# A change to a kernel

A Trainium2 kernel in raw Bass. Each change is traced through the code before it is run; then its result is given, and at the end why.

## The inputs

The reference program's inputs, by name, type and shape:

~~~text
x: float32 [128, 32, 512]
itok_B_78_3631: int32 [128]
itok_B_0_15: int32 [128]
itok_B_2_6: int32 [128]
L0_cond_log_dt: float32 [32]
L0_cond_C: float32 [32, 64, 2]
L0_cond_log_A_real: float32 [32, 64]
L0_cond_A_imag: float32 [32, 64]
L0_cond_D: float32 [32]
L1_cond_weights: float32 [16, 32, 32]
L2_cond_weights: float32 [16, 32, 32]
L3_cond_W_gate: float32 [1376, 512]
L3_cond_W_up: float32 [1376, 512]
L3_cond_W_down: float32 [512, 1376]
L3_cond_A_gate: float32 [1, 16, 16, 512]
L3_cond_B_gate: float32 [1, 16, 1376, 16]
L3_cond_A_up: float32 [1, 16, 16, 512]
L3_cond_B_up: float32 [1, 16, 1376, 16]
L3_cond_A_down: float32 [1, 16, 16, 1376]
L3_cond_B_down: float32 [1, 16, 512, 16]
~~~

## The kernel

This version passes the check below. Parts that the changes do not touch are left out, as marked.

~~~python
import math
from contextlib import ExitStack
import concourse.bass as bass
from concourse import mybir
ALU = mybir.AluOpType
ACT = mybir.ActivationFunctionType
F32 = mybir.dt.float32
F32R = mybir.dt.float32r
I32 = mybir.dt.int32
SP, ACTE = mybir.EngineType.SP, mybir.EngineType.Activation
B, C, T = 128, 32, 512
NS = 64
NCOND = 16
F = 1376
NA, RANK = 16, 16
P = 128
KT = T // P
FT = -(-F // P)
FTAIL = F - (FT - 1) * P
FP = FT * P
UI, UN = 32, T // 32
GB = P // C
NG = 2
BB = NG * GB
TB = BB * C
NBLK = B // BB
WGU = 2 * KT * FP
TN = GB * C
NT = B // GB
PAIRS = ((8, 11), (0, 4), (4, 8))
FW = {q: min(b * P, F) - a * P for q, (a, b) in enumerate(PAIRS)}
NAG = 2 * GB * RANK
KW = 2 * F + NAG
OFF_U = F + NAG
NAD = GB * RANK
DW = NAD + T + NAD
DH = (NAD + T) // 2
WA, WAD, WB, WBD = RANK * 2 * KT, RANK * FT, FT * 2 * P, T
WDJ = ((0, 4), (4, 8), (8, 11))
NW = 2 * KT + len(WDJ)
ROUND = 12582912.0
PIC = 3.1415925
# ... lines 43 to 46 left out
K_ID, K_BLK = 0, 128
K_N = 384
K_T, K_PU, K_PV, K_S = 0, 512, 528, 560
K_PN = 568
NTP = 4
NUW = 6
NWE, NUE = 6, 10
NW_KF, NW_T, NW_MLP = 4, 40, 30
UCOLS, VCOLS = C * UN, C * UI
X_SB = UCOLS
X_SBH = UCOLS + C
X_V = UCOLS + 2 * C
X_COS = X_V + VCOLS
X_CB = X_COS + UCOLS
X_N = X_CB + C
def cond_resid_kernel(nc, xT, x, lens, idx, ssm, dskip, cst, cstp, w1t, w2, wall, ta, tad, tb, tbd, out):
    kpad = nc.dram_tensor("kpad", (C, P + T), F32, kind="Internal").ap()
    x1p = nc.dram_tensor("x1p", (B * C, T), F32, kind="Internal").ap()
    tm_d = nc.dram_tensor("tm_d", (NCOND, C, 2, C), F32, kind="Internal").ap()
    x1p_bct = x1p.rearrange("(b c) t -> b c t", c=C)
    ctx = ExitStack()
    with ctx:
        def sem(name):
            return ctx.enter_context(nc.semaphore(name))
        def sbin(stack):
            return lambda name, shape, dt=F32: stack.enter_context(nc.sbuf_tensor(name, shape, dt))
        ps = ctx.enter_context(nc.psum_tensor("ps", [P, 8, 512], F32))
        gub = [ps[:, n, :] for n in range(4)]
        atp = ps[:, 4, :]
        misc = ps[:, 5, :]
        acc = [ps[:, 6 + n, 0:DH] for n in range(2)]
# ... lines 78 to 80 left out
        def split_buffers(name, shape):
            hi = sbin(ctx)(name + "_hi", shape, F32R)
            with ExitStack() as raw_only:
                raw = sbin(raw_only)(name + "_raw", shape)
            return hi, raw, sbin(ctx)(name + "_lo", shape, F32R)
        sb = sbin(ctx)
# ... lines 87 to 90 left out
        odd = sb("odd", [P, 1])
        mask4 = sb("mask4", [P, GB])
        wbd = sb("wbd", [P, 2, 2, P], F32R)
        wg_hi, wg_raw, wg_lo = split_buffers("wg", [P, KT, KW])
        with ExitStack() as early:
            ua = sbin(early)("ua", [P, NUW, 2, KT * B])
        wd_hi = sbin(ctx)("wd_hi", [P, FT, DW], F32R)
# ... lines 98 to 102 left out
        sb = sbin(ctx)
        mk = sb("mk", [P, T])
        prep = ExitStack()
        sb = sbin(prep)
        wms = sb("wms", [C, NCOND, 2, C])
        w1s = sb("w1s", [C, NCOND, C])
        w2s = sb("w2s", [C, NCOND, C])
        prep.close()
        sb = sbin(ctx)
        brs = [sb("braw0", [P, 4 * 2 * P])]
        bdraw = sb("bdraw", [P, T])
        mask = sb("mask", [P, GB * RANK])
        agraw = sb("agraw", [P, GB * WA])
        adraw = sb("adraw", [P, GB * WAD])
        x1_hi, xa, x1_lo = split_buffers("x1", [P, T])
        x1s = [x1_hi, x1_lo]
        xb = sb("xb", [P, T])
        prep = ExitStack()
        sb = sbin(prep)
        csp = sb("csp", [P, K_PN])
        pk = sb("pk", [P, 5, C])
# ... lines 124 to 129 left out
        zer = sb("zer", [C, P])
        kf = sb("kf", [UN, C, UI])
        prep.close()
        conv = ExitStack()
        sb = sbin(conv)
        tr = sb("tr", [P, NTP, 2, T])
        yo = sb("yo", [P, 2, 2, T])
        ux = sb("ux", [P, C // 2 - 2 * NUW, 2, KT * B])
        conv.close()
        sb = sbin(ctx)
        brs.append(sb("braw1", [P, 4 * 2 * P]))
        bst = sb("bst", [P, 2, 4 * 2 * P], F32R)
        bdst = sb("bdst", [P, T], F32R)
        x3n = sb("x3n", [P, 2, T])
        x3s = [sb("x3_hi", [P, KT, TN], F32R), sb("x3_lo", [P, KT, TN], F32R)]
        act_t = sb("act_t", [P, T])
        ats = [sb("at_hi", [P, T], F32R), sb("at_lo", [P, T], F32R)]
        tm = sb("tm", [P, 2, P])
        ts2 = [sb("t_hi", [P, 2, P], F32R), sb("t_lo", [P, 2, P], F32R)]
        tdm = sb("tdm", [P, P])
        tds = [sb("td_hi", [P, P], F32R), sb("td_lo", [P, P], F32R)]
        outb = sb("outb", [P, T])
        names = """pk cst cstp small lens w12 zer kf kout wm wms tst tt0 tt1 tt2 tt3 x0
            a1 da dch ph tg kuv kps whi wlo wlv y
            ev yst0 yst1 wz msk
            xin xsum x1hi x1lo wbd x3mm x3n x3t x3hi x3lo
# ... lines 156 to 159 left out
        def at(eng, value):
            return value if isinstance(value, int) else eng.snap(value)
        ident = cs[:, K_ID:K_ID + P]
        tvals = csp[:, K_T:K_T + T]
        def u_pair(q):
            return (ub[:, q] if q < NUW else ua[:, q - NUW] if q < 2 * NUW else ux[:, q - 2 * NUW])
        def load_toeplitz(eng, q):
            src = kpad[2 * q:2 * q + 2, 0:T]
            src = bass.AP(src.tensor, src.offset, [[1, P], [P + T, 2], [1, T]])
            eng.dma_start(tr[:, q % NTP], src).then_inc(s[f"tt{q % NTP}"], 16)
        def load_u(eng, q):
            eng.dma_start(u_pair(q), xT[2 * q:2 * q + 2].rearrange("c p w -> p c w")).then_inc(s[f"u{q}"], 16)
        def entries(engine, i, which, count, lo, hi):
            row = ixs[0:1, bass.ds((i * 2 + which) * BB + lo, hi - lo)]
            _, values = nc.values_load_multi_w_load_instructions(row, engines=(engine,), min_val=0, max_val=count - 1)
            return [bass.ds(v, 1) for v in values]
        pu = csp[:, K_PU:K_PU + UN]
        pv = csp[:, K_PV:K_PV + UI]
        def outer(eng, dst, col, powers, n):
            return eng.tensor_tensor(dst.rearrange("p (h n) -> p h n", n=n),
                                     sm[:, col, :].unsqueeze(2).to_broadcast([P, C, n]),
                                     powers.unsqueeze(1).to_broadcast([P, C, n]), ALU.mult)
        def w_part(gate_up, down, n):
            if n < 2 * KT:
                u, k = n // KT, n % KT
                return gate_up[:, k, u * OFF_U:u * OFF_U + F]
            j0, j1 = WDJ[n - 2 * KT]
            return down[:, j0:j1, NAD:NAD + T]
        def w_hbm(n):
            if n < 2 * KT:
                return wall[:, n * FP:n * FP + F]
            j0, j1 = WDJ[n - 2 * KT]
            return wall[:, WGU + j0 * T:WGU + j1 * T].rearrange("p (j t) -> p j t", t=T)
        def ad_slot(tile, p):
            o = (NAD + T) * p
            return tile[:, :, o:o + NAD]
        def ag_view(tile, u):
            o = F + u * NAD
            return tile[:, :, o:o + NAD].rearrange("p k (b r) -> p k b r", r=RANK)
        def ag_from(u):
            return agraw[:].rearrange("p (b r u k) -> p u k b r", b=GB, u=2, k=KT)[:, u]
        def ad_view(tile, p):
            return ad_slot(tile, p).rearrange("p j (b r) -> p j b r", r=RANK)
        def ad_from():
            return adraw[:].rearrange("p (b r j) -> p j b r", b=GB, j=FT)
        def b_view(p, q):
            n = PAIRS[q][1] - PAIRS[q][0]
            return bst[:, (p + q) % 2, 0:n * 2 * P].rearrange("p (u j f) -> p j u f", u=2, f=P)
        def b_from(p, q):
            n = PAIRS[q][1] - PAIRS[q][0]
            return brs[(p + q) % 2][:, 0:n * 2 * P].rearrange("p (j u f) -> p j u f", u=2, f=P)
        block = ctx.enter_context(nc.Block())
        @block.sync
        def _(sp):
            sp.dma_start(pk[:], ssm).then_inc(s["pk"], 16)
            sp.dma_start(csp[:], cstp).then_inc(s["cstp"], 16)
            sp.dma_start(cs[:], cst[:, 0:P]).then_inc(s["cst"], 16)
            sp.dma_start(w1s[:], w1t).then_inc(s["w12"], 16)
            sp.dma_start(w2s[:], w2).then_inc(s["w12"], 16)
            sp.dma_start(dsk[:], dskip).then_inc(s["small"], 16)
            sp.dma_start(leni[:], lens).then_inc(s["lens"], 16)
            sp.dma_start(ixs[:], idx).then_inc(s["small"], 16)
            def load_w(n):
                sp.dma_start(w_part(wg_raw, wd_raw, n), w_hbm(n)).then_inc(s[f"wl{n}"], 16)
            for n in range(NWE):
                load_w(n)
                load_u(sp, n)
            for q in range(NWE, NUE):
                load_u(sp, q)
            sp.wait_ge(s["wms"], 2)
            sp.dma_start(tm_d.rearrange("s c l d -> c s l d"), wms[:]).then_inc(s["tst"], 16)
            def load_wbd(t, e, p):
                if t is not None:
                    sp.wait_ge(s["x3mm"], t)
                for b in range(GB):
                    p0, p1 = b * C, (b + 1) * C
                    sp.dma_start(wbd[p0:p1, p, :, p0:p1].bitcast(F32), tm_d[e[b]].rearrange("a c l d -> (a c) l d")
                                 ).then_inc(s["wbd"], 16)
            def load_x(t):
                row = at(sp, t * TN)
                sp.wait_ge(s["x3mm"], t)
                sp.dma_start(xa[:], x1p[bass.ds(row, TN), :]).then_inc(s["xin"], 16)
                sp.dma_start(xb[:], x[bass.ds(row, TN), :]).then_inc(s["xin"], 16)
            def load_ag(t, e, first=False):
                if not first:
                    sp.wait_ge(s["aglo"], t)
                for b in range(GB):
                    sp.dma_start(agraw[:, b * WA:(b + 1) * WA], ta[e[b]].rearrange("a p w -> (a p) w")
                                 ).then_inc(s["ag"], 16)
            def load_ad(t, e, first=False):
                if not first:
                    sp.wait_ge(s["adlo"], t)
                for b in range(GB):
                    sp.dma_start(adraw[:, b * WAD:(b + 1) * WAD], tad[e[b]].rearrange("a p w -> (a p) w")
                                 ).then_inc(s["ad"], 16)
            def load_b(t, e, p, q, free=None):
                if free is not None:
                    sp.wait_ge(s["blo"], free)
                    sp.sem_inc(s["bfree"], 1)
                o, w = PAIRS[q][0] * 2 * P, (PAIRS[q][1] - PAIRS[q][0]) * 2 * P
                for b in range(GB):
                    rows = tb[e[b], :, o:o + w].rearrange("a k w -> (a k) w")
                    sp.dma_start(brs[(p + q) % 2][b * 2 * RANK:(b + 1) * 2 * RANK, 0:w],
                                 rows.unsqueeze(1).to_broadcast([RANK, 2, w])).then_inc(s[f"b{(p + q) % 2}"], 16)
            def load_bd(t, e, first=False):
                if not first:
                    sp.wait_ge(s["bdlo"], t)
                for b in range(GB):
                    rows = tbd[e[b]].rearrange("a k w -> (a k) w")
                    sp.dma_start(bdraw[b * 2 * RANK:(b + 1) * 2 * RANK, :],
                                 rows.unsqueeze(1).to_broadcast([RANK, 2, T])).then_inc(s["bd"], 16)
            def store_out(t):
                row = at(sp, t * TN)
                sp.wait_ge(s["evac"], t + 1)
                sp.dma_start(out[bass.ds(row, TN), :], outb[:]).then_inc(s["ost"], 16)
            def tile_io(t, p, here, there, mixes, first=False, last=False):
# ... lines 276 to 280 left out
                    load_ad(t + 1, there)
                    load_wbd(t if not first else None, mixes, 1 - p)
                    load_b(t + 1, there, 1 - p, 0, t * 3 + 2)
                if not first:
                    store_out(t - 1)
                if not last:
                    load_b(t + 1, there, 1 - p, 1, t * 3 + 3)
                    load_bd(t + 1, there)
            def block_io(i, first=False, last=False):
                here = entries(SP, i, 0, NA, 0, BB)
                there = None if last else entries(SP, i + 1, 0, NA, 0, GB)
                mixes = entries(SP, i, 1, NCOND, GB, BB)
                after = None if last else entries(SP, i + 1, 1, NCOND, 0, GB)
                if first:
                    load_b(0, here[0:GB], 0, 1)
                tile_io(i * 2, 0, here[0:GB], here[GB:], mixes, first=first)
                tile_io(i * 2 + 1, 1, here[GB:], there, after, last=last)
            sp.wait_ge(s["kout"], 32)
            for q in range(NTP):
                load_toeplitz(sp, q)
            sp.wait_ge(s["small"], 32)
            sp.wait_ge(s["wz"], 1)
            sp.wait_ge(s["tst"], 16)
            here = entries(SP, 0, 0, NA, 0, GB)
            mixes = entries(SP, 0, 1, NCOND, 0, GB)
            def alongside(q):
                if q < 2 * KT - NWE:
                    load_w(NWE + q)
                if 1 <= q <= C // 2 - NUE:
                    load_u(sp, NUE + q - 1)
                if q == NUW - 1:
                    for n in range(2 * KT, NW):
                        load_w(n)
                if q == NUW + 1:
                    load_wbd(None, mixes, 0)
                    sp.dma_start(xb[:], x[0:TN, :]).then_inc(s["x0"], 16)
                if q == NUW + 2:
                    load_ag(0, here, True)
                if q == NUW + 3:
                    load_b(0, here, 0, 0)
                if q == NUW + 4:
                    load_ad(0, here, True)
                if q == NUW + 5:
                    load_bd(0, here, True)
            def to_tile(c):
                sp.dma_start(xa[c:P:C, :], yo[0:GB, c // 2 % 2, c % 2, :]).then_inc(s["x0"], 16)
            def store_y(q):
                sp.dma_start(x1p_bct[:, 2 * q:2 * q + 2, :], yo[:, q % 2]).then_inc(s[f"yst{q % 2}"], 16)
            for q in range(C // 2 - 2):
                sp.wait_ge(s["ev"], 2 * q + 2)
                store_y(q)
                if q + NTP < C // 2:
                    load_toeplitz(sp, q + NTP)
                alongside(q)
            sp.wait_ge(s["ev"], C - 2)
            store_y(C // 2 - 2)
            to_tile(C - 4)
            to_tile(C - 3)
            sp.wait_ge(s["yst0"], 16 * (C // 4 - 1))
            sp.wait_ge(s["yst1"], 16 * (C // 4 - 1))
            for b in range(GB):
                sp.dma_start(xa[b * C:b * C + C - 4, :], x1p[b * C:b * C + C - 4, :]).then_inc(s["x0"], 16)
            sp.wait_ge(s["ev"], C - 1)
            to_tile(C - 2)
            sp.wait_ge(s["ev"], C)
            to_tile(C - 1)
            store_y(C // 2 - 1)
            sp.wait_ge(s["x0"], 16 * (5 + GB))
            sp.wait_ge(s["yst0"], 16 * C // 4)
            sp.wait_ge(s["yst1"], 16 * C // 4)
            block_io(0, first=True)
            with sp.Fori(1, NBLK - 1) as i:
# ... lines 353 to 357 left out
        def _(pool):
            nc.gpsimd.memset(zer[:], 0.0).then_inc(s["zer"], 1)
            nc.gpsimd.memset(wbd[:].bitcast(F32), 0.0).then_inc(s["wz"], 1)
            def w_low(n):
                pool.wait_ge(s["whi"], n + 1)
                nc.gpsimd.tensor_tensor(w_part(wg_lo, wd_lo, n), w_part(wg_raw, wd_raw, n),
                                        w_part(wg_hi, wd_hi, n).bitcast(F32), ALU.subtract).then_inc(s["wlo"], 1)
            pool.wait_ge(s["kf"], 1)
            for n in (0, 1, 2, 3, 4, 5, 8, 9, 10):
                w_low(n)
            sub = nc.gpsimd.tensor_tensor
            def x_sum(t):
                pool.wait_ge(s["xin"], t * 32)
                sub(xa[:], xa[:], xb[:], ALU.add).then_inc(s["xsum"], 1)
            def x1_low(t):
                pool.wait_ge(s["x1hi"], t + 1)
                sub(x1_lo[:], xa[:], x1_hi[:].bitcast(F32), ALU.subtract).then_inc(s["x1lo"], 1)
            def ag_low(t):
                pool.wait_ge(s["aghi"], t + 1)
                for u in range(2):
                    last = sub(ag_view(wg_lo, u), ag_from(u), ag_view(wg_hi, u).bitcast(F32), ALU.subtract)
                last.then_inc(s["aglo"], 1)
            def ad_low(t, p):
                pool.wait_ge(s["adhi"], t + 1)
                sub(ad_view(wd_lo, p), ad_from(), ad_view(wd_hi, p).bitcast(F32), ALU.subtract).then_inc(s["adlo"], 1)
            def b_low(t, p, q):
                pool.wait_ge(s["bhi"], t * 3 + q + 1)
                v = b_view(p, q)
                sub(v, b_from(p, q), v.bitcast(F32), ALU.subtract).then_inc(s["blo"], 1)
            def bd_low(t):
                pool.wait_ge(s["bdhi"], t + 1)
                sub(bdst[:], bdraw[:], bdst[:].bitcast(F32), ALU.subtract).then_inc(s["bdlo"], 1)
            ag_low(0)
            ad_low(0, 0)
            b_low(0, 0, 0)
            def tile_lows(t, p, last=False):
                if not last:
                    x_sum(t + 1)
                b_low(t, p, 1)
                if not last:
                    ag_low(t + 1)
                    x1_low(t + 1)
                b_low(t, p, 2)
                bd_low(t)
                if not last:
                    ad_low(t + 1, 1 - p)
                    b_low(t + 1, 1 - p, 0)
            with pool.Fori(0, NBLK - 1) as i:
                tile_lows(i * 2, 0)
                tile_lows(i * 2 + 1, 1)
            tile_lows(NT - 2, 0)
            tile_lows(NT - 1, 1, last=True)
        @block.scalar
        def _(act):
            def w_high(chunks):
                for n in chunks:
                    act.wait_ge(s[f"wl{n}"], 16)
                    nc.scalar.activation(w_part(wg_hi, wd_hi, n), w_part(wg_raw, wd_raw, n), ACT.Copy
                                         ).then_inc(s["whi"], 1)
# ... lines 417 to 419 left out
            nc.scalar.activation(sm[:, 4, :], sm[:, 2, :], ACT.Tanh, scale=0.5).then_inc(s["a1"], 1)
            act.wait_ge(s["cstp"], 16)
            for h in range(C):
                last = nc.scalar.activation(ex[:, h, :], csp[:, K_PU:K_PU + UN + UI], ACT.Exp, scale=sm[:, 2, h:h + 1])
# ... lines 424 to 428 left out
            nc.scalar.activation(xs[:, X_V:X_COS], xs[:, X_V:X_COS], ACT.Sin, bias=csp[:, K_S + 3:K_S + 4]
                                 ).then_inc(s["tg"], 1)
            act.wait_ge(s["wm"], 1)
            wm3 = wmp.rearrange("c (s d) -> c s d", d=C)
            nc.scalar.activation(wms[:, :, 0, :].bitcast(F32R), wm3, ACT.Copy).then_inc(s["wms"], 1)
            w_high(range(1, NWE))
            act.wait_ge(s["kf"], 1)
            act.dma_start(kpad[:, P - 1:P - 1 + T].rearrange("h (i j) -> i h j", j=UI), kf[:]).then_inc(s["kout"], 16)
            w_high(range(NWE, 2 * KT))
            act.wait_ge(s["y"], 4 * NUW)
            w_high(range(8, NW))
            copy = nc.scalar.activation
            def x1_high(t):
                act.wait_ge(s["xsum"], t + 1)
                copy(x1_hi[:], xa[:], ACT.Copy).then_inc(s["x1hi"], 1)
            def x3_copy(t, p):
                act.wait_ge(s["x3mm"], t + 1)
                copy(x3n[:, p, :], misc, ACT.Copy).then_inc(s["x3n"], 1)
            def x3_high(t):
                act.wait_ge(s["x3t"], t + 1)
                copy(x3s[0][:].rearrange("p k n -> p (k n)"), misc, ACT.Copy).then_inc(s["x3hi"], 1)
            def ag_high(t, first=False):
                act.wait_ge(s["ag"], (t + 1) * 16 * GB)
                if not first:
                    act.wait_ge(s["la"], t)
                for u in range(2):
                    last = copy(ag_view(wg_hi, u), ag_from(u), ACT.Copy)
                last.then_inc(s["aghi"], 1)
            def ad_high(t, p, free=None):
                act.wait_ge(s["ad"], (t + 1) * 16 * GB)
                if free is not None:
                    act.wait_ge(s["td"], free)
                copy(ad_view(wd_hi, p), ad_from(), ACT.Copy).then_inc(s["adhi"], 1)
            def b_high(t, p, q, free=None):
                slot = (p + q) % 2
                act.wait_ge(s[f"b{slot}"], (t * 3 + q - slot) * 8 * GB + 16 * GB)
                if free is not None:
                    act.wait_ge(s["gu"], free)
                copy(b_view(p, q), b_from(p, q), ACT.Copy, scale=odd[:, 0:1]).then_inc(s["bhi"], 1)
            def bd_high(t, first=False):
                act.wait_ge(s["bd"], (t + 1) * 16 * GB)
                if not first:
                    act.wait_ge(s["accd"], t)
                copy(bdst[:], bdraw[:], ACT.Copy, scale=odd[:, 0:1]).then_inc(s["bdhi"], 1)
            def silu(t, p, q):
                w = FW[q]
                act.wait_ge(s["gu"], t * 3 + q + 1)
                copy(act_t[:, 0:w], gub[2 * ((p + q) % 2)][:, 0:w], ACT.Silu).then_inc(s["silu"], 1)
            def a_high(t, q):
                n = PAIRS[q][1] - PAIRS[q][0]
                act.wait_ge(s["att"], t * 3 + q + 1)
                copy(ats[0][:, 0:n * P], atp[:, 0:n * P], ACT.Copy).then_inc(s["ahi"], 1)
            def t_high(t):
                act.wait_ge(s["tmt"], t + 1)
                copy(ts2[0][:].rearrange("p u n -> p (u n)"), misc[:, 0:2 * P], ACT.Copy).then_inc(s["thi2"], 1)
            def td_high(t):
                act.wait_ge(s["tdt"], t + 1)
                copy(tds[0][:], misc[:, 0:P], ACT.Copy).then_inc(s["tdhi"], 1)
            ag_high(0, True)
            ad_high(0, 0)
            x1_high(0)
            act.wait_ge(s["y"], C)
            act.wait_ge(s["yst0"], 16 * C // 4)
            act.wait_ge(s["yst1"], 16 * C // 4)
            x3_copy(0, 0)
            x3_high(0)
            act.wait_ge(s["msk"], 1)
            b_high(0, 0, 0)
            def tile_act(t, p, first=False, last=False):
                if not first:
                    silu(t - 1, 1 - p, 2)
                    a_high(t - 1, 2)
                t_high(t)
                b_high(t, p, 1, None if first else t * 3)
                silu(t, p, 0)
                if not first:
                    td_high(t - 1)
                a_high(t, 0)
                if not last:
                    ag_high(t + 1)
                    x1_high(t + 1)
                b_high(t, p, 2, t * 3 + 1)
                silu(t, p, 1)
                bd_high(t, first)
                a_high(t, 1)
                if not last:
                    x3_copy(t + 1, 1 - p)
                    ad_high(t + 1, 1 - p, None if first else t)
                    b_high(t + 1, 1 - p, 0, t * 3 + 2)
                    x3_high(t + 1)
# ... lines 519 to 529 left out
        def _(dve):
            chain = [0]
            def link(ins):
                chain[0] += 1
                ins.then_inc(s["dch"], 1)
                dve.wait_ge(s["dch"], chain[0])
            V = nc.vector
            def w_low(n):
                dve.wait_ge(s["whi"], n + 1)
                V.tensor_tensor(w_part(wg_lo, wd_lo, n), w_part(wg_raw, wd_raw, n),
                                w_part(wg_hi, wd_hi, n).bitcast(F32), ALU.subtract).then_inc(s["wlv"], 1)
            def v(n):
                return sm[:, n, :]
            DT, EA, A_, BI, TH = 0, 1, 2, 3, 4
# ... lines 544 to 589 left out
            def pair(n):
                return sm[:, n:n + 2, :]
            def twice(a):
                return a.unsqueeze(1).to_broadcast([P, 2, C])
# ... lines 594 to 620 left out
            link(V.scalar_tensor_tensor(out=v(QQ), in0=v(TI), scalar=sre, in1=v(T2), op0=ALU.mult, op1=ALU.add))
            dve.wait_ge(s["a1"], 2)
            dve.wait_ge(s["tg"], 2)
            V.tensor_tensor(xs[:, X_V:X_COS].rearrange("p (h n) -> p h n", n=UI),
                            xs[:, X_V:X_COS].rearrange("p (h n) -> p h n", n=UI), ex[:, :, UN:UN + UI], ALU.mult)
# ... lines 626 to 630 left out
                                 v(PP).unsqueeze(2).to_broadcast([P, C, UN]), ALU.mult))
            link(V.tensor_tensor(kk[:, 0:UCOLS], kk[:, UCOLS:2 * UCOLS], kk[:, 0:UCOLS], ALU.subtract))
            V.tensor_tensor(us3, us3, ex[:, :, 0:UN], ALU.mult).then_inc(s["kuv"], 1)
            dve.wait_ge(s["wms"], 1)
            V.tensor_tensor(wms[:, :, 1, :].bitcast(F32R), wmp.rearrange("c (s d) -> c s d", d=C),
                            wms[:, :, 0, :], ALU.subtract).then_inc(s["wms"], 1)
            for n in range(2):
                dve.wait_ge(s["kps"], n + 1)
                last = V.tensor_scalar(kf[:].rearrange("i h j -> i (h j)")[:, n * 512:(n + 1) * 512], kp[n], 2.0,
                                       None, ALU.mult)
            link(last)
            dve.wait_ge(s["small"], 32)
            d0 = kf[0:1, :, 0:1].rearrange("i h j -> i (h j)")
            V.tensor_tensor(d0, d0, dsk[:], ALU.add).then_inc(s["kf"], 1)
            link(V.tensor_scalar(atp[:, 2 * P:3 * P], ident, 0.0, None, ALU.mult))
            link(V.tensor_reduce(odd[:], ident.rearrange("p (n e) -> p n e", e=2)[:, :, 1:2], mybir.AxisListType.XY, ALU.add))
            link(V.tensor_reduce(mask4[:], ident.rearrange("p (b e) -> p b e", b=GB), mybir.AxisListType.X, ALU.add))
            V.tensor_scalar(mask[:].rearrange("p (b r) -> p b r", b=GB), mask4[:].unsqueeze(2).to_broadcast([P, GB, RANK]),
                            0.5, None, ALU.mult).then_inc(s["msk"], 1)
            dve.wait_ge(s["msk"], 1)
            for h in range(C):
                q = h // 2
                if h in (10, 12):
                    w_low(NWE + (h - 10) // 2)
                dve.wait_ge(s["y"], h + 1)
                if q >= 2:
                    dve.wait_ge(s[f"yst{q % 2}"], 16 * (q // 2))
                V.tensor_tensor(yo[:, q % 2, h % 2, :], yp[h % 4], mk[:], ALU.mult).then_inc(s["ev"], 1)
            tt = V.tensor_tensor
            def x3_low(t):
                dve.wait_ge(s["x3hi"], t + 1)
                tt(x3s[1][:].rearrange("p k n -> p (k n)"), misc, x3s[0][:].rearrange("p k n -> p (k n)").bitcast(F32),
                   ALU.subtract).then_inc(s["x3lo"], 1)
            def t_mask(t, p):
                dve.wait_ge(s["la"], t + 1)
                dup = [2, NAD, 2]
                tt(tm[:].rearrange("p u (n e) -> p u n e", e=2),
                   gub[2 * (p % 2)][:, FW[0]:FW[0] + NAG].rearrange("p (u n) -> p u n", u=2).unsqueeze(3).to_broadcast([P] + dup),
                   mask[:].unsqueeze(1).unsqueeze(3).to_broadcast([P] + dup), ALU.mult).then_inc(s["tm"], 1)
            def t_low(t):
                dve.wait_ge(s["thi2"], t + 1)
                tt(ts2[1][:].rearrange("p u n -> p (u n)"), misc[:, 0:2 * P],
                   ts2[0][:].rearrange("p u n -> p (u n)").bitcast(F32), ALU.subtract).then_inc(s["tlo2"], 1)
            def act_mul(t, p, q):
                w = FW[q]
                dve.wait_ge(s["silu"], t * 3 + q + 1)
                tt(act_t[:, 0:w], act_t[:, 0:w], gub[2 * ((p + q) % 2) + 1][:, 0:w], ALU.mult).then_inc(s["mul"], 1)
            def a_low(t, q):
                n = PAIRS[q][1] - PAIRS[q][0]
                dve.wait_ge(s["ahi"], t * 3 + q + 1)
                tt(ats[1][:, 0:n * P], atp[:, 0:n * P], ats[0][:, 0:n * P].bitcast(F32), ALU.subtract
                   ).then_inc(s["alo"], 1)
            def td_mask(t, p):
                dve.wait_ge(s["td"], t + 1)
                cols = acc[0][:, 0:NAD] if p == 0 else acc[1][:, DH - NAD:DH]
                dup = [NAD, 2]
                tt(tdm[:].rearrange("p (n e) -> p n e", e=2), cols.unsqueeze(2).to_broadcast([P] + dup),
                   mask[:].unsqueeze(2).to_broadcast([P] + dup), ALU.mult).then_inc(s["tdm"], 1)
            def td_low(t):
                dve.wait_ge(s["tdhi"], t + 1)
                tt(tds[1][:], misc[:, 0:P], tds[0][:].bitcast(F32), ALU.subtract).then_inc(s["tdlo"], 1)
            def out_sum(t, p, stored=None):
                dve.wait_ge(s["accd"], t + 1)
                if stored is not None:
                    dve.wait_ge(s["ost"], stored)
                cut = DH - NAD if p == 0 else DH
                left = acc[0][:, NAD:DH] if p == 0 else acc[0]
                right = acc[1] if p == 0 else acc[1][:, 0:DH - NAD]
                tt(outb[:, 0:cut], left, x3n[:, p, 0:cut], ALU.add)
                tt(outb[:, cut:T], right, x3n[:, p, cut:T], ALU.add).then_inc(s["evac"], 1)
            dve.wait_ge(s["x0"], 16 * (5 + GB))
            tt(xa[:], xa[:], xb[:], ALU.add).then_inc(s["xsum"], 1)
            dve.wait_ge(s["x1hi"], 1)
            tt(x1_lo[:], xa[:], x1_hi[:].bitcast(F32), ALU.subtract).then_inc(s["x1lo"], 1)
            x3_low(0)
            def tile_dve(t, p, first=False, second=False, last=False):
                if not first:
                    act_mul(t - 1, 1 - p, 2)
                t_mask(t, p)
                if not first:
                    a_low(t - 1, 2)
                t_low(t)
                if not first:
                    td_mask(t - 1, 1 - p)
                act_mul(t, p, 0)
                if not first:
                    td_low(t - 1)
                a_low(t, 0)
                if not first:
                    out_sum(t - 1, 1 - p, None if second else (t - 1) * 16)
                act_mul(t, p, 1)
                a_low(t, 1)
                if not last:
                    x3_low(t + 1)
# ... lines 725 to 737 left out
        def _(pe):
# ... lines 739 to 742 left out
            for c in range(NCOND):
# ... lines 744 to 747 left out
                last = mm(o, idc, idc, start=False, stop=True)
            last.then_inc(s["wm"], 1)
            pe.wait_ge(s["kuv"], 1)
            for h in range(C):
# ... lines 752 to 756 left out
            PASSES = ((0, 0), (0, 1), (1, 0))
            def keep_warm(bank, n):
                for _ in range(n):
                    mm(bank[:, 0:2 * P], wg_hi[:, 0, 0:P], wg_hi[:, 0, 0:2 * P], start=True, stop=True)
            pe.wait_ge(s["whi"], 1)
            pe.wait_ge(s["wms"], 2)
            keep_warm(misc, NW_KF)
            pe.wait_ge(s["kf"], 1)
            keep_warm(misc, NW_T)
            for h in range(C):
                q = h // 2
                if h % 2 == 0:
                    pe.wait_ge(s[f"u{q}"], 16)
                    pe.wait_ge(s[f"tt{q % NTP}"], 16 * (q // NTP) + 16)
                if h >= 4:
                    pe.wait_ge(s["ev"], h - 3)
                for c in range(KT):
                    last = mm(yp[h % 4][:, c * P:T], u_pair(q)[:, h % 2, c * P:(c + 1) * P],
# ... lines 775 to 777 left out
            wds = [wd_hi, wd_lo]
            def mix(t, p):
                pe.wait_ge(s["x1hi"], t + 1)
                pe.wait_ge(s["wbd"], (t + 1) * 16 * GB)
                mm(misc, wbd[:, p, 0, :], x1_hi[:], start=True, stop=False)
                mm(misc, wbd[:, p, 1, :], x1_hi[:], start=False, stop=False)
                pe.wait_ge(s["x1lo"], t + 1)
                mm(misc, wbd[:, p, 0, :], x1_lo[:], start=False, stop=True).then_inc(s["x3mm"], 1)
            def x3_turn(t, p):
                pe.wait_ge(s["x3n"], t + 1)
                for k in range(KT):
                    last = nc.tensor.transpose(misc[:, k * P:(k + 1) * P], x3n[:, p, k * P:(k + 1) * P], ident)
                last.then_inc(s["x3t"], 1)
            def chunk(p, q, u):
                bank = gub[2 * ((p + q) % 2) + u]
                w = FW[q]
                o = u * OFF_U + PAIRS[q][0] * P
                n = w + NAG if (q == 0 and u == 0) else w
                for k in range(KT):
                    for a, b in PASSES:
                        last = mm(bank[:, 0:n], x3s[a][:, k, :], wgs[b][:, k, o:o + n],
                                  start=(k == 0 and a + b == 0), stop=False, skip_group_check=True)
                return last
            def lora_b(t, p, q):
                pe.wait_ge(s["blo"], t * 3 + q + 1)
                w = FW[q]
                n = (PAIRS[q][1] - PAIRS[q][0]) * P
                for u in range(2):
                    for a in range(2):
                        last = mm(gub[2 * ((p + q) % 2) + u][:, 0:w], ts2[a][:, u, :],
                                  bst[:, (p + q) % 2, u * n:u * n + w], start=False, stop=(a == 1),
                                  skip_group_check=True)
                last.then_inc(s["gu"], 1)
            def t_turn(t):
                pe.wait_ge(s["tm"], t + 1)
                for u in range(2):
                    last = nc.tensor.transpose(misc[:, u * P:(u + 1) * P], tm[:, u, :], ident)
                last.then_inc(s["tmt"], 1)
            def td_turn(t):
                pe.wait_ge(s["tdm"], t + 1)
                nc.tensor.transpose(misc[:, 0:P], tdm[:], ident).then_inc(s["tdt"], 1)
            def a_turn(t, q):
                pe.wait_ge(s["mul"], t * 3 + q + 1)
                j0, j1 = PAIRS[q]
                for j in range(j0, j1):
                    m = P if j < FT - 1 else FTAIL
                    o = (j - j0) * P
                    last = nc.tensor.transpose(atp[0:m, o:o + P], act_t[:, o:o + m], ident)
                last.then_inc(s["att"], 1)
            def down(t, p, q):
                pe.wait_ge(s["alo"], t * 3 + q + 1)
                j0, j1 = PAIRS[q]
                for j in range(j0, j1):
                    m = P if j < FT - 1 else FTAIL
                    for a, b in PASSES:
                        for h in range(2):
                            o = NAD * p + h * DH
                            last = mm(acc[h], ats[a][0:m, (j - j0) * P:(j - j0 + 1) * P], wds[b][0:m, j, o:o + DH],
                                      start=(q == 0 and j == j0 and a + b == 0), stop=False, skip_group_check=True)
                if q == 2:
                    last.then_inc(s["td"], 1)
            def lora_b_down(t, p):
                pe.wait_ge(s["tdlo"], t + 1)
                pe.wait_ge(s["bdlo"], t + 1)
                cut = DH - NAD if p == 0 else DH
                left = acc[0][:, NAD:DH] if p == 0 else acc[0]
                right = acc[1] if p == 0 else acc[1][:, 0:DH - NAD]
                for a in range(2):
                    mm(left, tds[a][:], bdst[:, 0:cut], start=False, stop=(a == 1), skip_group_check=True)
                    last = mm(right, tds[a][:], bdst[:, cut:T], start=False, stop=(a == 1), skip_group_check=True)
                last.then_inc(s["accd"], 1)
            keep_warm(atp, NW_MLP)
            mix(0, 0)
            keep_warm(atp, 4)
            x3_turn(0, 0)
            keep_warm(atp, 10)
            pe.wait_ge(s["ev"], C)
            pe.wait_ge(s["wlo"], 6)
            pe.wait_ge(s["wlv"], 2)
            def tile_pe(t, p, first=False, last=False):
                pe.wait_ge(s["x3lo"], t + 1)
                pe.wait_ge(s["aglo"], t + 1)
                chunk(p, 0, 0).then_inc(s["la"], 1)
                if not first:
                    a_turn(t - 1, 2)
                chunk(p, 0, 1)
                t_turn(t)
                if not first:
                    down(t - 1, 1 - p, 2)
                pe.wait_ge(s["tlo2"], t + 1)
                lora_b(t, p, 0)
                chunk(p, 1, 0)
                if not first:
                    td_turn(t - 1)
                a_turn(t, 0)
                chunk(p, 1, 1)
                if not first:
                    lora_b_down(t - 1, 1 - p)
                lora_b(t, p, 1)
                chunk(p, 2, 0)
                if not first:
                    pe.wait_ge(s["evac"], t)
                else:
                    pe.wait_ge(s["wlo"], 9)
                pe.wait_ge(s["adlo"], t + 1)
                down(t, p, 0)
                a_turn(t, 1)
                if not last:
                    mix(t + 1, 1 - p)
                chunk(p, 2, 1)
                lora_b(t, p, 2)
                if not last:
                    x3_turn(t + 1, 1 - p)
                down(t, p, 1)
# ... lines 892 to 902 left out
def kernel(**inputs):
# ... lines 904 to 910 left out
    def twice(a):
        return np.concatenate([a.T, a.T], axis=0)
    ssm = np.stack([np.broadcast_to(g["L0_cond_log_dt"], (P, C)), twice(g["L0_cond_log_A_real"]),
                    twice(g["L0_cond_A_imag"]), twice(g["L0_cond_C"][..., 0]), twice(g["L0_cond_C"][..., 1])], axis=1)
    cst = np.zeros((P, K_N), np.float32)
    cst[:, K_ID:K_ID + P] = np.eye(P)
    cst[:, K_BLK:K_BLK + TB] = 0.5 * np.kron(np.eye(BB), np.ones((RANK, C)))
    cstp = np.zeros((P, K_PN), np.float32)
# ... lines 919 to 928 left out
    def hidden(w):
        o = np.zeros((P, KT, FP), np.float32)
        o[:, :, :F] = w.T.reshape(KT, P, F).transpose(1, 0, 2)
        return o.reshape(P, KT * FP)
# ... lines 933 to 956 left out
    for name, a in arrays.items():
        a = np.ascontiguousarray(a)
        feeds["in_" + name] = a
        args.append(nc.dram_tensor("in_" + name, a.shape, mb.dt.from_np(a.dtype), kind="ExternalInput").ap())
    args.append(nc.dram_tensor("out_x", (B * C, T), mb.dt.from_np(np.dtype("float32")), kind="ExternalOutput").ap())
# ... lines 962 to 965 left out
~~~

## The check

Each version is built for the chip and then run in the instruction-level simulator with its race detector on. The run must end, and the outputs must be finite and agree with the reference within bounds. A version can fail by a data race, a semaphore race, a deadlock, NaN or inf, wrong values, a read of memory that it has not written, or a refusal by the build. The simulator fills memory that was never written with NaN and refuses most reads of bytes that still belong to an earlier tile.

## Change 1, to the kernel above

~~~diff
--- before.py
+++ after.py
@@ -51,7 +51,8 @@
 NTP = 4
 NUW = 6
 NWE, NUE = 6, 10
-NW_KF, NW_T, NW_MLP = 4, 40, 30
+NCX, CT = 2, 24
+NW_KF, NW_T = 4, 40
 UCOLS, VCOLS = C * UN, C * UI
 X_SB = UCOLS
 X_SBH = UCOLS + C
@@ -63,6 +64,7 @@
     kpad = nc.dram_tensor("kpad", (C, P + T), F32, kind="Internal").ap()
     x1p = nc.dram_tensor("x1p", (B * C, T), F32, kind="Internal").ap()
     tm_d = nc.dram_tensor("tm_d", (NCOND, C, 2, C), F32, kind="Internal").ap()
+    tm_f = nc.dram_tensor("tm_f", (NCOND, C, C), F32, kind="Internal").ap()
     x1p_bct = x1p.rearrange("(b c) t -> b c t", c=C)
     ctx = ExitStack()
     with ctx:
@@ -91,6 +93,7 @@
         odd = sb("odd", [P, 1])
         mask4 = sb("mask4", [P, GB])
         wbd = sb("wbd", [P, 2, 2, P], F32R)
+        wx = sb("wx", [GB, NCX, P])
         wg_hi, wg_raw, wg_lo = split_buffers("wg", [P, KT, KW])
         with ExitStack() as early:
             ua = sbin(early)("ua", [P, NUW, 2, KT * B])
@@ -105,12 +108,12 @@
         prep = ExitStack()
         sb = sbin(prep)
         wms = sb("wms", [C, NCOND, 2, C])
+        wmf = sb("wmf", [C, NCOND, C])
         w1s = sb("w1s", [C, NCOND, C])
         w2s = sb("w2s", [C, NCOND, C])
         prep.close()
         sb = sbin(ctx)
         brs = [sb("braw0", [P, 4 * 2 * P])]
-        bdraw = sb("bdraw", [P, T])
         mask = sb("mask", [P, GB * RANK])
         agraw = sb("agraw", [P, GB * WA])
         adraw = sb("adraw", [P, GB * WAD])
@@ -137,19 +140,20 @@
         ux = sb("ux", [P, C // 2 - 2 * NUW, 2, KT * B])
         conv.close()
         sb = sbin(ctx)
-        brs.append(sb("braw1", [P, 4 * 2 * P]))
-        bst = sb("bst", [P, 2, 4 * 2 * P], F32R)
-        bdst = sb("bdst", [P, T], F32R)
         x3n = sb("x3n", [P, 2, T])
         x3s = [sb("x3_hi", [P, KT, TN], F32R), sb("x3_lo", [P, KT, TN], F32R)]
+        brs.append(sb("braw1", [P, 4 * 2 * P]))
         act_t = sb("act_t", [P, T])
+        bdst = sb("bdst", [P, T], F32R)
+        bdraw = sb("bdraw", [P, T])
+        bst = sb("bst", [P, 2, 4 * 2 * P], F32R)
         ats = [sb("at_hi", [P, T], F32R), sb("at_lo", [P, T], F32R)]
         tm = sb("tm", [P, 2, P])
         ts2 = [sb("t_hi", [P, 2, P], F32R), sb("t_lo", [P, 2, P], F32R)]
         tdm = sb("tdm", [P, P])
         tds = [sb("td_hi", [P, P], F32R), sb("td_lo", [P, P], F32R)]
         outb = sb("outb", [P, T])
-        names = """pk cst cstp small lens w12 zer kf kout wm wms tst tt0 tt1 tt2 tt3 x0
+        names = """pk cst cstp small lens w12 zer kf kout wm wms tst tt0 tt1 tt2 tt3 x0 xt0 xt1 wx x3h
             a1 da dch ph tg kuv kps whi wlo wlv y
             ev yst0 yst1 wz msk
             xin xsum x1hi x1lo wbd x3mm x3n x3t x3hi x3lo
@@ -179,6 +183,8 @@
             return eng.tensor_tensor(dst.rearrange("p (h n) -> p h n", n=n),
                                      sm[:, col, :].unsqueeze(2).to_broadcast([P, C, n]),
                                      powers.unsqueeze(1).to_broadcast([P, C, n]), ALU.mult)
+        def x3_part(n, h):
+            return x3s[n][:, 2 * h:2 * h + 2, :].rearrange("p k n -> p (k n)")
         def w_part(gate_up, down, n):
             if n < 2 * KT:
                 u, k = n // KT, n % KT
@@ -226,8 +232,9 @@
                 load_u(sp, n)
             for q in range(NWE, NUE):
                 load_u(sp, q)
-            sp.wait_ge(s["wms"], 2)
+            sp.wait_ge(s["wms"], 3)
             sp.dma_start(tm_d.rearrange("s c l d -> c s l d"), wms[:]).then_inc(s["tst"], 16)
+            sp.dma_start(tm_f.rearrange("s c d -> c s d"), wmf[:]).then_inc(s["tst"], 16)
             def load_wbd(t, e, p):
                 if t is not None:
                     sp.wait_ge(s["x3mm"], t)
@@ -281,7 +288,9 @@
                     load_ad(t + 1, there)
                     load_wbd(t if not first else None, mixes, 1 - p)
                     load_b(t + 1, there, 1 - p, 0, t * 3 + 2)
-                if not first:
+                if first:
+                    load_bd(0, here, True)
+                else:
                     store_out(t - 1)
                 if not last:
                     load_b(t + 1, there, 1 - p, 1, t * 3 + 3)
@@ -299,8 +308,8 @@
             for q in range(NTP):
                 load_toeplitz(sp, q)
             sp.wait_ge(s["small"], 32)
-            sp.wait_ge(s["wz"], 1)
-            sp.wait_ge(s["tst"], 16)
+            sp.wait_ge(s["wz"], 3)
+            sp.wait_ge(s["tst"], 32)
             here = entries(SP, 0, 0, NA, 0, GB)
             mixes = entries(SP, 0, 1, NCOND, 0, GB)
             def alongside(q):
@@ -314,38 +323,36 @@
                 if q == NUW + 1:
                     load_wbd(None, mixes, 0)
                     sp.dma_start(xb[:], x[0:TN, :]).then_inc(s["x0"], 16)
+                if q == NUW + 6:
+                    for b in range(GB):
+                        sp.dma_start(wx[b:b + 1, :, b * C:(b + 1) * C], tm_f[mixes[b], C - NCX:C, :]).then_inc(s["wx"], 16)
                 if q == NUW + 2:
                     load_ag(0, here, True)
                 if q == NUW + 3:
                     load_b(0, here, 0, 0)
                 if q == NUW + 4:
                     load_ad(0, here, True)
-                if q == NUW + 5:
-                    load_bd(0, here, True)
             def to_tile(c):
-                sp.dma_start(xa[c:P:C, :], yo[0:GB, c // 2 % 2, c % 2, :]).then_inc(s["x0"], 16)
+                sp.dma_start(xa[c:P:C, :], yo[0:GB, c // 2 % 2, c % 2, :]).then_inc(s[f"xt{c // 2 % 2}"], 16)
             def store_y(q):
                 sp.dma_start(x1p_bct[:, 2 * q:2 * q + 2, :], yo[:, q % 2]).then_inc(s[f"yst{q % 2}"], 16)
-            for q in range(C // 2 - 2):
+            for q in range(C // 2):
                 sp.wait_ge(s["ev"], 2 * q + 2)
+                if CT <= 2 * q < C - NCX:
+                    to_tile(2 * q)
+                    to_tile(2 * q + 1)
                 store_y(q)
                 if q + NTP < C // 2:
                     load_toeplitz(sp, q + NTP)
                 alongside(q)
-            sp.wait_ge(s["ev"], C - 2)
-            store_y(C // 2 - 2)
-            to_tile(C - 4)
-            to_tile(C - 3)
-            sp.wait_ge(s["yst0"], 16 * (C // 4 - 1))
-            sp.wait_ge(s["yst1"], 16 * (C // 4 - 1))
-            for b in range(GB):
-                sp.dma_start(xa[b * C:b * C + C - 4, :], x1p[b * C:b * C + C - 4, :]).then_inc(s["x0"], 16)
-            sp.wait_ge(s["ev"], C - 1)
-            to_tile(C - 2)
-            sp.wait_ge(s["ev"], C)
-            to_tile(C - 1)
-            store_y(C // 2 - 1)
-            sp.wait_ge(s["x0"], 16 * (5 + GB))
+                if 2 * q == CT + 2:
+                    sp.wait_ge(s["yst0"], 16 * (CT // 4))
+                    sp.wait_ge(s["yst1"], 16 * (CT // 4))
+                    for b in range(GB):
+                        sp.dma_start(xa[b * C:b * C + CT, :], x1p[b * C:b * C + CT, :]).then_inc(s["x0"], 16)
+            sp.wait_ge(s["x0"], 16 * (1 + GB))
+            sp.wait_ge(s["xt0"], 64)
+            sp.wait_ge(s["xt1"], 32)
             sp.wait_ge(s["yst0"], 16 * C // 4)
             sp.wait_ge(s["yst1"], 16 * C // 4)
             block_io(0, first=True)
@@ -358,6 +365,8 @@
         def _(pool):
             nc.gpsimd.memset(zer[:], 0.0).then_inc(s["zer"], 1)
             nc.gpsimd.memset(wbd[:].bitcast(F32), 0.0).then_inc(s["wz"], 1)
+            nc.gpsimd.memset(wx[:], 0.0).then_inc(s["wz"], 1)
+            nc.gpsimd.memset(xa[:], 0.0).then_inc(s["wz"], 1)
             def w_low(n):
                 pool.wait_ge(s["whi"], n + 1)
                 nc.gpsimd.tensor_tensor(w_part(wg_lo, wd_lo, n), w_part(wg_raw, wd_raw, n),
@@ -431,6 +440,7 @@
             act.wait_ge(s["wm"], 1)
             wm3 = wmp.rearrange("c (s d) -> c s d", d=C)
             nc.scalar.activation(wms[:, :, 0, :].bitcast(F32R), wm3, ACT.Copy).then_inc(s["wms"], 1)
+            nc.scalar.activation(wmf[:], wm3, ACT.Copy).then_inc(s["wms"], 1)
             w_high(range(1, NWE))
             act.wait_ge(s["kf"], 1)
             act.dma_start(kpad[:, P - 1:P - 1 + T].rearrange("h (i j) -> i h j", j=UI), kf[:]).then_inc(s["kout"], 16)
@@ -488,11 +498,13 @@
             ad_high(0, 0)
             x1_high(0)
             act.wait_ge(s["y"], C)
+            x3_copy(0, 0)
+            act.wait_ge(s["x3t"], 1)
+            for h in range(2):
+                copy(x3_part(0, h), misc[:, h * 2 * P:(h + 1) * 2 * P], ACT.Copy).then_inc(s["x3hi" if h else "x3h"], 1)
+            act.wait_ge(s["msk"], 1)
             act.wait_ge(s["yst0"], 16 * C // 4)
             act.wait_ge(s["yst1"], 16 * C // 4)
-            x3_copy(0, 0)
-            x3_high(0)
-            act.wait_ge(s["msk"], 1)
             b_high(0, 0, 0)
             def tile_act(t, p, first=False, last=False):
                 if not first:
@@ -631,7 +643,7 @@
                                  v(PP).unsqueeze(2).to_broadcast([P, C, UN]), ALU.mult))
             link(V.tensor_tensor(kk[:, 0:UCOLS], kk[:, UCOLS:2 * UCOLS], kk[:, 0:UCOLS], ALU.subtract))
             V.tensor_tensor(us3, us3, ex[:, :, 0:UN], ALU.mult).then_inc(s["kuv"], 1)
-            dve.wait_ge(s["wms"], 1)
+            dve.wait_ge(s["wms"], 2)
             V.tensor_tensor(wms[:, :, 1, :].bitcast(F32R), wmp.rearrange("c (s d) -> c s d", d=C),
                             wms[:, :, 0, :], ALU.subtract).then_inc(s["wms"], 1)
             for n in range(2):
@@ -645,6 +657,7 @@
             link(V.tensor_scalar(atp[:, 2 * P:3 * P], ident, 0.0, None, ALU.mult))
             link(V.tensor_reduce(odd[:], ident.rearrange("p (n e) -> p n e", e=2)[:, :, 1:2], mybir.AxisListType.XY, ALU.add))
             link(V.tensor_reduce(mask4[:], ident.rearrange("p (b e) -> p b e", b=GB), mybir.AxisListType.X, ALU.add))
+            dve.wait_ge(s["tst"], 32)
             V.tensor_scalar(mask[:].rearrange("p (b r) -> p b r", b=GB), mask4[:].unsqueeze(2).to_broadcast([P, GB, RANK]),
                             0.5, None, ALU.mult).then_inc(s["msk"], 1)
             dve.wait_ge(s["msk"], 1)
@@ -655,6 +668,13 @@
                 dve.wait_ge(s["y"], h + 1)
                 if q >= 2:
                     dve.wait_ge(s[f"yst{q % 2}"], 16 * (q // 2))
+                if h >= CT + 4:
+                    dve.wait_ge(s[f"xt{q % 2}"], 32)
+                if h == C - 1:
+                    dve.wait_ge(s["x0"], 16 * (1 + GB))
+                    dve.wait_ge(s["xt0"], 64)
+                    dve.wait_ge(s["xt1"], 32)
+                    V.tensor_tensor(xa[:], xa[:], xb[:], ALU.add).then_inc(s["xsum"], 1)
                 V.tensor_tensor(yo[:, q % 2, h % 2, :], yp[h % 4], mk[:], ALU.mult).then_inc(s["ev"], 1)
             tt = V.tensor_tensor
             def x3_low(t):
@@ -698,11 +718,12 @@
                 right = acc[1] if p == 0 else acc[1][:, 0:DH - NAD]
                 tt(outb[:, 0:cut], left, x3n[:, p, 0:cut], ALU.add)
                 tt(outb[:, cut:T], right, x3n[:, p, cut:T], ALU.add).then_inc(s["evac"], 1)
-            dve.wait_ge(s["x0"], 16 * (5 + GB))
-            tt(xa[:], xa[:], xb[:], ALU.add).then_inc(s["xsum"], 1)
             dve.wait_ge(s["x1hi"], 1)
             tt(x1_lo[:], xa[:], x1_hi[:].bitcast(F32), ALU.subtract).then_inc(s["x1lo"], 1)
-            x3_low(0)
+            for h in range(2):
+                dve.wait_ge(s["x3hi" if h else "x3h"], 1)
+                tt(x3_part(1, h), misc[:, h * 2 * P:(h + 1) * 2 * P], x3_part(0, h).bitcast(F32), ALU.subtract
+                   ).then_inc(s["x3lo" if h else "x3h"], 1)
             def tile_dve(t, p, first=False, second=False, last=False):
                 if not first:
                     act_mul(t - 1, 1 - p, 2)
@@ -759,7 +780,7 @@
                 for _ in range(n):
                     mm(bank[:, 0:2 * P], wg_hi[:, 0, 0:P], wg_hi[:, 0, 0:2 * P], start=True, stop=True)
             pe.wait_ge(s["whi"], 1)
-            pe.wait_ge(s["wms"], 2)
+            pe.wait_ge(s["wms"], 3)
             keep_warm(misc, NW_KF)
             pe.wait_ge(s["kf"], 1)
             keep_warm(misc, NW_T)
@@ -788,12 +809,12 @@
                 for k in range(KT):
                     last = nc.tensor.transpose(misc[:, k * P:(k + 1) * P], x3n[:, p, k * P:(k + 1) * P], ident)
                 last.then_inc(s["x3t"], 1)
-            def chunk(p, q, u):
+            def chunk(p, q, u, ks=range(KT)):
                 bank = gub[2 * ((p + q) % 2) + u]
                 w = FW[q]
                 o = u * OFF_U + PAIRS[q][0] * P
                 n = w + NAG if (q == 0 and u == 0) else w
-                for k in range(KT):
+                for k in ks:
                     for a, b in PASSES:
                         last = mm(bank[:, 0:n], x3s[a][:, k, :], wgs[b][:, k, o:o + n],
                                   start=(k == 0 and a + b == 0), stop=False, skip_group_check=True)
@@ -846,18 +867,36 @@
                     mm(left, tds[a][:], bdst[:, 0:cut], start=False, stop=(a == 1), skip_group_check=True)
                     last = mm(right, tds[a][:], bdst[:, cut:T], start=False, stop=(a == 1), skip_group_check=True)
                 last.then_inc(s["accd"], 1)
-            keep_warm(atp, NW_MLP)
-            mix(0, 0)
+            pe.wait_ge(s["x1hi"], 1)
+            pe.wait_ge(s["wbd"], 16 * GB)
+            pe.wait_ge(s["wx"], 16 * GB)
+            for l in range(2):
+                mm(misc, wbd[:, 0, l, :], x1_hi[:], start=(l == 0), stop=False, skip_group_check=True)
+            def mix_late(n):
+                q = C // 2 - 1
+                pe.wait_ge(s["ev"], C - NCX + n + 1)
+                return mm(misc, wx[:, n, :], yo[0:GB, q % 2, n, :], start=False, stop=False, skip_group_check=True)
+            mix_late(0)
+            pe.wait_ge(s["x1lo"], 1)
+            mm(misc, wbd[:, 0, 0, :], x1_lo[:], start=False, stop=False, skip_group_check=True)
+            mix_late(1).then_inc(s["x3mm"], 1)
             keep_warm(atp, 4)
             x3_turn(0, 0)
-            keep_warm(atp, 10)
+            keep_warm(atp, 6)
             pe.wait_ge(s["ev"], C)
             pe.wait_ge(s["wlo"], 6)
             pe.wait_ge(s["wlv"], 2)
             def tile_pe(t, p, first=False, last=False):
-                pe.wait_ge(s["x3lo"], t + 1)
-                pe.wait_ge(s["aglo"], t + 1)
-                chunk(p, 0, 0).then_inc(s["la"], 1)
+                if first:
+                    pe.wait_ge(s["x3h"], 2)
+                    pe.wait_ge(s["aglo"], 1)
+                    chunk(p, 0, 0, range(KT // 2))
+                    pe.wait_ge(s["x3lo"], 1)
+                    chunk(p, 0, 0, range(KT // 2, KT)).then_inc(s["la"], 1)
+                else:
+                    pe.wait_ge(s["x3lo"], t + 1)
+                    pe.wait_ge(s["aglo"], t + 1)
+                    chunk(p, 0, 0).then_inc(s["la"], 1)
                 if not first:
                     a_turn(t - 1, 2)
                 chunk(p, 0, 1)
~~~

### Trace

1. Hunks in order.
- Constants: `NCX, CT = 2, 24`; `NW_MLP` goes.
- DRAM `tm_f`; SBUF `wx` [4, 2, 128] and `wmf` (prep).
- `bdraw` leaves the front; the tail order becomes x3n, x3s, braw1, act_t, bdst, bdraw, bst, ats and so on.
- Semaphores xt0, xt1, wx, x3h. Helper `x3_part`.
- SP: wms wait 3, second tst DMA, first `load_bd` moved into `tile_io`, wz 3, tst 32, wx loads at q=12, rewritten store loop.
- Pool: memsets of wx and xa.
- ACT: wmf copy; x3 split in halves; yst waits later.
- DVE: wms 2, tst 32 before mask, xt waits, xa sum at h=31, split x3 low.
- PE: wms 3, `chunk` with `ks`, first mix opened up with `mix_late`, tile 0 split at x3h.

2. Front aliasing, in bytes from the prep base. Prep holds wms 0–4096, wmf 4096–6144, w1s 6144–8192, w2s 8192–10240. Afterwards braw0 takes 0–4096, mask 4096–4352, agraw 4352–6400, adraw 6400–9216, x1_hi 9216–11264, xa 11264–13312. Does the early Pool memset of xa hit prep data? It starts above 10240, so no. Does mask overwrite wmf before the DMA reads it? `dve.wait_ge(s["tst"], 32)` needs both 16-counts of the two DMAs. The loads into braw0, agraw and adraw are issued by SP after the same count. w1s and w2s feed PE, and wms=3 lies behind `wm`; x1_hi is written by ACT, which waited on wm itself.

3. wms counts. ACT increments to 1 and 2, DVE waits 2 and makes 3. SP and PE wait 3. The ACT reads of wmp therefore end before the DVE read starts. DVE's mask wait on tst cannot cycle, since DVE gave its wms increment earlier.

4. Tail aliasing, base at tr. tr is 0–16384, yo 16384–24576, ux 24576–40960. x3n is 0–4096, x3s 4096–8192, braw1 8192–12288, act_t to 14336, bdst to 16384, bdraw 16384–18432, bst 18432–26624, ats to 30720, and outb ends at 37376, inside conv's extent. Who overwrites yo while it is still read? bdraw lands on yo[0,0]; SP issues it after yst0, yst1, xt0=64 and xt1=32, so every DMA reading yo is finished. bst slot 0 is 18432–22528 and covers yo[1,0], which `mix_late(0)` reads. ACT's `b_high(0,0,0)` follows `act.wait_ge(s["x3t"], 1)`, which follows x3n, which follows x3mm on the last late matmul. It also follows both yst waits, and xsum carries the xt waits. x3n and x3s are written after `act.wait_ge(s["y"], C)`, when tr has been consumed. braw1 is loaded after ev=32.

5. Store loop. q=0: ev≥2, store, no tile copy. q=12: ev≥26, `to_tile(24)`, `to_tile(25)` give xt0=32. q=13 gives xt1=32, q=14 gives xt0=64, and q=15 is excluded by 2q<30. At q=13 the waits are yst0≥96 and yst1≥96 with stores 12 and 13 already issued. Could store 12's partial counts satisfy yst0 in place of store 10? DVE at h=24 waited yst0≥96 before writing, and ev≥26 precedes store 12's issue, so store 10 had landed; h=26 does the same for yst1 and store 11. Rows 0–23 are then complete in x1p.

6. DVE reuse of yo. h=28 and 29 wait xt0≥32, when only the two q=12 copies exist; h=30 and 31 wait xt1≥32. At h=31 the sum waits x0≥80 (xb plus four loads), xt0≥64 and xt1≥32. The q=14 copies need ev≥30, given after h=29, so no cycle. xa rows c=30 and 31 are the memset zeros: SP waits wz≥3 before any load there, and no DMA names them.

7. Values of the first mix. `wx[b, n, b*C+d]` holds tm_f[s, 30+n, d]; the rest is zero. Each load is [1,2,32] on both sides. The late matmul has K=4, both operands fp32 in SBUF, N=512 into one bank. It adds y of channels 30 and 31, while x of those channels is already in xa. The sum is xa's three-pass product plus two exact terms. `start=(l == 0)` covers all of misc once; later ones accumulate. No matmul stops this group, but `skip_group_check=True` is on each; the printed chunk code likewise has `t_mask` read columns before any stop. The Trainium skill's PSUM page says last_mm has no effect and a synchronised mid-group read is allowed.

8. PE progress: x1hi needs xsum at h=31, which needs y≥32, already given by conv. `mix_late(0)` needs ev≥31; x1lo needs x1hi; `mix_late(1)` needs ev≥32. Then x3mm, ACT copy, x3n, transposes, x3t. No cycle. x1_lo aliases xa, and its write waits for ACT's read through x1hi.

9. x3 halves. ACT raises x3h to 1; DVE waits 1, writes lo of k=0,1 and makes 2; PE waits 2 and runs k=0,1. Then x3hi and x3lo reach 1, as `t + 1` later expects. k=2,3 run with start False. Counts agree.

10. Does ACT's second half overlap DVE's first half? DVE starts on misc columns 0–255 when x3h is 1, while ACT reads columns 256–511. Both are in bank 5, all quadrants, with nothing between them. The Trainium skill's PSUM page says two engines on one bank and quadrant collide, read against read included. The bytes are disjoint and neither access writes the bank, so this is no conflict of data. Whether the check's detector counts two reads cannot be told from the printed code. It stays an open risk.

11. Moved `load_bd(0)`. It follows `load_b` with free 2, so SP needs blo≥2. Pool's second `b_low` comes from ACT's `b_high(0,0,1)`, which precedes `bd_high(0)` in ACT's order. The next `load_bd(1)` waits bdlo≥1, given after bd_high(0). Part of `tile_io` is left out; the printed order has no cycle.

12. Space: wx adds 1024 bytes, the front loses 2048, and the tail stays inside conv. `NW_MLP` has no printed use left; the removed warm matmuls carried no wait.

13. Weighing: orders, counts and values close. The riskiest new data access, bst over yo[1,0], is closed by the x3t wait. The one remaining doubt is the read-read bank overlap of step 10, which moves no bytes wrongly by itself in a simulator. The forecast is a pass, with a bank conflict as the alternative.

Verdict before the run: it passes the check (chance of passing: 62 in 100).

### Result

The version failed with a data race.

~~~text
PsumBankConflict: PSUM bank conflict (core 0): DVE READ(ps) and the earlier Activation READ(ps) both use PSUM bank 5, partitions 0-31, and nothing orders them: the earlier instruction is Activation instruction #58 and engine DVE is only synchronized with Activation instructions through #57.
Prior Instruction I-1979 : ACT Activation out=[dt.float32r@x3_hi_set+256:[[512, 128], [1, 256]]] in=[dt.float32@ps_set+2816:[[4096, 128], [1, 256]], 0, 1, 0] func=ActivationFunctionType.Copy  update:S[s_x3hi]++1
Current Instruction I-2522 : DVE TensorTensor wait:S[s_x3h]>=1 out=[dt.float32r@x3_lo_set:[[512, 128], [1, 256]]] in=[dt.float32@ps_set+2560:[[4096, 128], [1, 256]], dt.float32@x3_hi_set:[[512, 128], [1, 256]]] op=AluOpType.subtract  update:S[s_x3h]++1
~~~

## Trying a fix

Step 10 found this: the conflict is in bank 5, `I-1979` being Activation #58 on columns 256-511 and `I-2522` the DVE read released by `s_x3h` at #57. The repair must make DVE's first `misc` read wait for `x3hi`, while PE keeps its halves.

~~~diff
--- before.py
+++ after.py
@@ -721,4 +721,5 @@
             dve.wait_ge(s["x1hi"], 1)
             tt(x1_lo[:], xa[:], x1_hi[:].bitcast(F32), ALU.subtract).then_inc(s["x1lo"], 1)
+            dve.wait_ge(s["x3hi"], 1)
             for h in range(2):
                 dve.wait_ge(s["x3hi" if h else "x3h"], 1)
~~~

`x3hi` reaches 1 only when ACT has finished both copies, so neither DVE read of `misc` can overlap one. ACT's copies wait for nothing that DVE does after the new wait, so no cycle arises. `x3h` still goes from 1 to 2 for PE, and `x3hi` and `x3lo` still end at 1. No space changes. The remaining doubt is a fault that this stop hid, in the `yo` overlays or in a part left out. A pass is likely. Chance of passing: 80 in 100.

The patched version passed the check.

The pass confirms that DVE's first subtract, held until `x3hi` is 1, no longer meets an ACT read in bank 5, and that no further fault showed; the patched version was not run on a chip. The patch cures the fault. It gives up the overlap of DVE's first subtract with ACT's second copy, so the `x3h` wait before that subtract is redundant. PE can still start on `k` 0 and 1 before `x3lo`.

## Why change 1 failed

The deciding rule is in the Trainium skill's PSUM page: two engines may not use one bank and quadrant at once, reads against reads and disjoint columns included. The old kernel was protected because one `x3_high(0)` copy read all of `misc` and `x3_low(0)` waited for its `x3hi`.

A chip would be harmed if the reads overlap, which is likely as ACT's copies are adjacent (not run). The PSUM page reports that ACT-read against DVE-read raised `PSUM_COLLISION` on every measured execute, with mostly wrong data read.

The trace in hindsight. Step 10 found the exact pair and cited the right rule, then judged it wrongly: "The bytes are disjoint and neither access writes the bank, so this is no conflict of data." It also said that whether the detector counts two reads "cannot be told from the printed code". That second remark is true of the printed text, which does not name bank conflicts. The first remark set aside the rule that the step had just cited, and an unordered pair that breaks that rule should have counted as a fault.

Step 13 again judged the pair by the bytes it moves, with "moves no bytes wrongly by itself in a simulator", and so forecast a pass although the pair was unordered. Step 3 had noted the pattern done properly: DVE's `wms` wait rose to 2, so both ACT reads of `wmp` end before DVE's read begins. The `x3h` wait of 1 lets DVE start after only one of ACT's two reads of `misc`; the patched version adds the missing wait through `x3hi`.

The space and alias figures in steps 2, 4 and 12 recount correctly.

To carry over. When a change splits one PSUM evacuation into parts so that a second engine can start early, check that the engines work in different banks or quadrants, or that a wait keeps their accesses apart. Disjoint columns of one bank do not suffice, even when both engines only read.
